# A change to a kernel

A Trainium2 kernel in Tile. Each change is traced through the code before it is run; then its result is given, and at the end why.

## The inputs

From the reference program:

~~~python
kernel_name = 'mk_adaln_attn_ffn_d2_seqx_r4_682ef0'
~~~

The reference program's inputs, by name, type and shape:

~~~text
x: float32 [2, 1024, 256]
cond_8: float32 [2, 8]
L0_cond_weight: float32 [8, 256, 256]
L0_cond_mask: float32 [256, 256]
L0_cond_bias: float32 [256]
L0_attn_wq: float32 [2, 256, 128]
L0_attn_wk: float32 [2, 256, 128]
L0_attn_wv: float32 [2, 256, 128]
L0_attn_wo: float32 [256, 256]
L0_cond2_W_up: float32 [8, 512, 256]
L0_cond2_b_up: float32 [8, 512]
L0_cond2_W_gate: float32 [8, 512, 256]
L0_cond2_b_gate: float32 [8, 512]
L0_cond2_W_down: float32 [8, 256, 512]
L0_cond2_b_down: float32 [8, 256]
L0_ffn_Wg: float32 [8, 256]
L0_ffn_W1: float32 [8, 256, 1024]
L0_ffn_W2: float32 [8, 512, 256]
L1_cond_skill_gate: float32 [8, 256, 1024]
L1_cond_skill_up: float32 [8, 256, 1024]
L1_cond_skill_down: float32 [8, 1024, 256]
L1_cond_shared_gate: float32 [256, 1024]
L1_cond_shared_up: float32 [256, 1024]
L1_cond_shared_down: float32 [1024, 256]
L1_attn_Wg: float32 [256, 256]
L1_attn_bg: float32 [256]
L1_attn_Wc: float32 [256, 256]
L1_attn_bc: float32 [256]
L1_cond2_W_base: float32 [256, 256]
L1_cond2_b_base: float32 [256]
L1_cond2_As: float32 [8, 16, 256]
L1_cond2_Bs: float32 [8, 256, 16]
L1_ffn_W1: float32 [1024, 256]
L1_ffn_b1: float32 [1024]
L1_ffn_W2: float32 [256, 1024]
L1_ffn_b2: float32 [256]
~~~

## The kernel

This version passes the check below. Parts that the changes do not touch are left out, as marked.

~~~python
from contextlib import ExitStack
import numpy as np
import concourse.bass as bass
import concourse.tile as tile
from concourse import mybir
from concourse.masks import make_identity
F32 = mybir.dt.float32
F16 = mybir.dt.float16
BF = mybir.dt.bfloat16
U32 = mybir.dt.uint32
AF = mybir.ActivationFunctionType
ALU = mybir.AluOpType
AX = mybir.AxisListType
PSUM = bass.MemoryType.PSUM
DRAM = bass.MemoryType.DRAM
P = 128
NT = 2048
TC = 4
CW = 512
E = 8
CAP = 640
NSC = 9216
def body(tc, A, out, dbg=None):
    nc = tc.nc
    act, dve, pool, pe = nc.scalar, nc.vector, nc.gpsimd, nc.tensor
    def opn(name, **kw):
        es = ExitStack()
        return es, es.enter_context(tc.tile_pool(name=name, bufs=1, reuse_waits="tile", **kw))
# ... lines 29 to 31 left out
    dp = s_dp.enter_context(tc.tile_pool(name="dp", bufs=1, space=DRAM))
    s_pt, pt = opn("pt", space=PSUM)
    s_ps, pss = opn("pss", space=PSUM)
    s_b0, lb0 = opn("lb0", side="left")
    s_b1, lb1 = opn("lb1", side="left")
# ... lines 37 to 39 left out
    def dump(name, ap):
        if dbg is not None and name in dbg:
            nc.sync.dma_start(dbg[name], ap)
    PT = [pt, 3]
    def psum(name, shape=(P, CW), dt=F32):
        return PT[0].tile(list(shape), dt, tag="t", name=name, bufs=PT[1])
    def mm3(ps, terms, start=True, stop=True):
        n = len(terms)
        for i, (wh, wl, ah, al) in enumerate(terms):
            pe.matmul(ps, lhsT=wh, rhs=ah, start=start and i == 0, stop=False)
            pe.matmul(ps, lhsT=wl, rhs=ah, start=False, stop=False)
        for i, (wh, wl, ah, al) in enumerate(terms):
            pe.matmul(ps, lhsT=wh, rhs=al, start=False, stop=stop and i == n - 1)
    def raw_tile(name):
        return wp.tile([P, 1024], F32, tag="raw", name=name, bufs=4)
    def pair_tile(p, tag, name, bufs):
        return p.tile([P, 2, 2, CW], F16, tag=tag, name=name, bufs=bufs)
    def split_w(hi, lo, src, scale, eng=None):
        if eng is pool:
            pool.tensor_scalar_mul(src, src, scale)
            act.copy(hi, src)
            pool.tensor_tensor(lo, src, hi, ALU.subtract)
            return
        act.activation(hi, src, AF.Copy, scale=scale)
        dve.scalar_tensor_tensor(lo, src, scale, hi, ALU.mult, ALU.subtract)
    def split_ps(dst, m, ps, bias=None, scale=1.0, cols=slice(0, CW)):
        hi, lo = dst[:, m, 0, cols], dst[:, m, 1, cols]
        if bias is not None:
            act.activation(hi, ps, AF.Identity, bias=bias)
            dve.scalar_tensor_tensor(lo, ps, bias, hi, ALU.add, ALU.subtract)
        else:
            act.activation(hi, ps, AF.Copy, scale=scale)
            dve.scalar_tensor_tensor(lo, ps, scale, hi, ALU.mult, ALU.subtract)
    def split_sb(dst, m, src, eng=None, cols=slice(0, CW)):
        act.copy(dst[:, m, 0, cols], src)
        (eng or dve).tensor_tensor(dst[:, m, 1, cols], src, dst[:, m, 0, cols], ALU.subtract)
    fl = lambda a: a.rearrange("p k o -> p (k o)")
    condbc = cp.tile([P, 2, E], F32, name="condbc")
    nc.sync.dma_start(fl(condbc), A["cond"].rearrange("b g -> (b g)").partition_broadcast(P))
    xres = []
    for t in range(TC):
        x_t = cp.tile([P, 2, CW], F32, name=f"xres{t}")
        xres.append(x_t)
    wraw = []
    for g2 in range(4):
        r = raw_tile(f"wc{g2}")
        for i in range(2):
            nc.sync.dma_start(
                r[:, i * 512:(i + 1) * 512], A["wc"][:, g2 * 1024 + i * 512:g2 * 1024 + (i + 1) * 512])
        wraw.append(r)
    qr0 = la1.tile([P, 1024], F32, tag="pf", name="qr0", bufs=2)
    qr1 = la1.tile([P, 1024], F32, tag="pf", name="qr1", bufs=2)
# ... lines 92 to 94 left out
    pb = cp.tile([P, 18], F32, name="pb")
# ... lines 96 to 98 left out
    rope = la2.tile([P, 3, 8, 32], F32, name="rope")
# ... lines 100 to 102 left out
    ident = cp.tile([P, P], F32, name="ident")
    make_identity(nc, ident)
    identb = cp.tile([P, P], BF, name="identb")
    pool.tensor_copy(identb, ident)
    cmask = cp.tile([P, P], BF, name="cmask")
    pool.memset(cmask, 0.0)
    pool.affine_select(out=cmask, in_=cmask, pattern=[[-1, P]], compare_op=ALU.is_ge,
                       fill=-1e30, base=0, channel_multiplier=1)
    tri = cp.tile([P, P], BF, name="tri")
    pool.memset(tri, 1.0)
    pool.affine_select(out=tri, in_=tri, pattern=[[1, P]], compare_op=ALU.is_gt,
                       fill=0.0, base=0, channel_multiplier=-1)
    c64 = cp.tile([64, P], F16, name="c64")
    pool.memset(c64, 64.0)
    onesb = cp.tile([P, P], BF, name="onesb")
    pool.memset(onesb, 1.0)
    zero = cp.tile([P, 256], F16, name="zero")
    pool.memset(zero, 0.0)
    xe = dp.tile([NSC, 512], F16, name="xe")
    eo = dp.tile([E * CAP, 256], F32, name="eo")
    zrow = xe[0:E * CAP].rearrange("(e p n) (g f) -> e p (n g) f", e=E, p=P, g=2)
    def zero_init(e):
        nc.sync.dma_start(zrow[e], zero.unsqueeze(1).to_broadcast([P, 2 * CAP // P, 256]))
    wb = []
    wt0 = la1.tile([P, 1024], F32, tag="ph", name="wt0", bufs=3)
    wt1 = la1.tile([P, 1024], F32, tag="ph", name="wt1", bufs=3)
    def w_bot(b):
        h = la2.tile([P, 2, 256], F16, name=f"wbh{b}")
        l = la2.tile([P, 2, 256], F16, name=f"wbl{b}")
        for k in range(2):
            acc = wt0[:, b * 512 + k * 256:b * 512 + (k + 1) * 256]
            for g in range(E):
                src = wraw[g // 2][:, (g % 2) * 512 + k * 256:(g % 2) * 512 + (k + 1) * 256]
                y = condbc[:, b, g:g + 1]
                if b == 0 and (k == 0 or g > 4):
                    if g == 0:
                        dve.tensor_scalar(acc, src, y, None, ALU.mult)
                    else:
                        dve.scalar_tensor_tensor(acc, src, y, acc, ALU.mult, ALU.add)
                elif g == 0:
                    act.activation(acc, src, AF.Copy, scale=y)
                else:
                    tmp = wt1[:, (g % 4) * 256:(g % 4 + 1) * 256]
                    act.activation(tmp, src, AF.Copy, scale=y)
                    pool.tensor_tensor(acc, acc, tmp, ALU.add)
        for k in range(2):
            acc = wt0[:, b * 512 + k * 256:b * 512 + (k + 1) * 256]
            dve.scalar_tensor_tensor(acc, acc, 32.0, qr0[:, k * 256:(k + 1) * 256], ALU.mult, ALU.mult)
            act.copy(h[:, k], acc)
            dve.tensor_tensor(l[:, k], acc, h[:, k], ALU.subtract)
        wb.append((h, l))
    w_bot(0)
    bs = cp.tile([P, 18], F32, name="bs")
    act.mul(bs[:, 0:2], pb[:, 0:2], 32.0)
    act.mul(bs[:, 2:4], pb[:, 2:4], 0.5)
    act.mul(bs[:, 6:8], pb[:, 6:8], 64.0)
    wqh = la2.tile([P, 2, 768], F16, name="wqh")
    wql = la2.tile([P, 2, 768], F16, name="wql")
    split_w(wqh[:, 0, 0:512], wql[:, 0, 0:512], qr0[:, 512:1024], 16.0)
    split_w(wqh[:, 0, 512:768], wql[:, 0, 512:768], qr1[:, 0:256], 16.0)
    split_w(wqh[:, 1], wql[:, 1], qr1[:, 256:1024], 16.0)
    QK, VS, OS, PO, MX, LT = {}, {}, {}, {}, {}, [None]
    x1s = [None] * TC
    SQ = (0,3)
    LQ = []
    def qkv(t):
        b, j = t // 2, t % 2
        if j == 0:
            QK[b] = la1.tile([P, 4, 2, 1024], F16, tag="qk", name=f"qk{b}", bufs=2)
            VS[b] = la1.tile([P, 8, 2, 256], F16, tag="vs", name=f"vs{b}", bufs=2)
        xs = pair_tile(la2, "x0", f"x0s{t}", 1)
        for m in range(2):
            split_sb(xs, m, xres[t][:, m], dve if t == 0 else pool)
        hs = pair_tile(la2, "hs", f"hs{t}", 2)
        for mo in range(2):
            ps = psum(f"pc{t}{mo}")
            osl = slice(mo * P, (mo + 1) * P)
            h, l = wb[b]
            mm3(ps, [(h[:, k, osl], l[:, k, osl], xs[:, k, 0], xs[:, k, 1]) for k in range(2)])
            split_ps(hs, mo, ps, bias=bs[:, mo:mo + 1])
        dump(f"hs{t}", hs)
        vs = VS[b]
        for tb in range(4):
            kc = 4 * j + tb
            tsl = slice(tb * P, (tb + 1) * P)
            hp_ = [(hs[:, k, 0, tsl], hs[:, k, 1, tsl]) for k in range(2)]
            big = pss.tile([P, 1024], F32, tag="s", name=f"pa{t}{tb}", bufs=2) if t in SQ and tb % 2 else None
            ps = psum(f"pq{t}{tb}") if big is None else big[:, 0:CW]
            mm3(ps, [(*hp_[k], wqh[:, k, 0:512], wql[:, k, 0:512]) for k in range(2)])
            pv = ps.rearrange("p (h d) -> p h d", h=4)
            pr = pv[:, :, 0:64].rearrange("p h (e i) -> p h e i", e=2)
            ra = la2.tile([P, 4, 2, 32], F32, tag="ra", name="ra", bufs=2)
            rb = la2.tile([P, 4, 2, 32], F32, tag="rb", name="rb", bufs=2)
            cs_ = rope[:, 0, kc].unsqueeze(1).unsqueeze(1).to_broadcast([P, 4, 2, 32])
            sn_ = rope[:, 1:3, kc].unsqueeze(1).to_broadcast([P, 4, 2, 32])
            dve.tensor_tensor(ra, pr, cs_, ALU.mult)
            dve.tensor_tensor(rb, pr[:, :, ::-1, :], sn_, ALU.mult)
            lp_ = pool.tensor_tensor(ra, ra, rb, ALU.add)
            qh = la2.tile([P, 4, 2, P], F16, tag="qh", name="qh", bufs=2)
            rv = ra.rearrange("p h e i -> p h (e i)")
            act.copy(qh[:, :, 0, 0:64], rv)
            pool.tensor_tensor(qh[:, :, 1, 0:64], rv, qh[:, :, 0, 0:64], ALU.subtract)
            act.activation(qh[:, :, 0, 64:128], pv[:, :, 64:128], AF.Copy, scale=1.0 / 64)
            dve.scalar_tensor_tensor(qh[:, :, 1, 64:128], pv[:, :, 64:128], 1.0 / 64, qh[:, :, 0, 64:128], ALU.mult, ALU.subtract)
            tr = nc.sync.dma_start_transpose(QK[b].rearrange("p a l t -> p (a l) t")[:, :, kc * P:(kc + 1) * P],
                                        qh.rearrange("p h l d -> p (h l d)"))
            LT[0] = tr = tr.ins
            if t < 2:
                with tc.issue_after(tr):
                    zero_init(4 * t + tb)
            ps = psum(f"pv{t}{tb}", (P, 256)) if big is None else big[:, CW:CW + 256]
            mm3(ps, [(*hp_[k], wqh[:, k, 512:768], wql[:, k, 512:768]) for k in range(2)])
            LQ[:] = [lp_.ins, act.activation(vs[:, kc, 0], ps, AF.Copy, scale=1.0 / 64).ins]
            dve.scalar_tensor_tensor(vs[:, kc, 1], ps, 1.0 / 64, vs[:, kc, 0], ALU.mult, ALU.subtract)
    SC = 1.0 / (64.0 * 128.0)
    LN256 = 5.545177444479562
    def att_scores(b, qt, heads):
        nk = (qt + 1) * P
        nh = len(heads)
        qsl = slice(qt * P, (qt + 1) * P)
        s = pss.tile([P, 1024], F32, tag="s", name=f"s{b}{qt}{heads[0]}", bufs=2)
        for i, hd in enumerate(heads):
            qs, ks = QK[b][:, hd], QK[b][:, 2 + hd]
            for c0 in range(0, nk, CW):
                c1 = min(nk, c0 + CW)
# ... lines 228 to 234 left out
        if heads[0] == 0:
            MX[b, qt] = la1.tile([P, 4, 2], F32, tag="mx", name=f"mx{b}{qt}", bufs=4)
        mx = MX[b, qt]
        h0 = heads[0]
        if nh == 2:
            dve.tensor_reduce(mx[:, 0], s.rearrange("p (h n) -> p h n", h=2)[:, :, 0:nk], AX.X, ALU.max)
        else:
            dve.tensor_reduce(mx[:, 0, h0:h0 + 1], s[:, 0:nk], AX.X, ALU.max)
        dve.tensor_scalar(mx[:, 1, h0:h0 + nh], mx[:, 0, h0:h0 + nh], -SC, LN256, ALU.mult, ALU.add)
        pf = la1.tile([P, 1024], F32, tag="pf", name="pf", bufs=2)
        ph = la1.tile([P, 2048], F16, tag="ph", name="ph", bufs=3)
        phv = ph[:, 0:nh * 2 * nk].rearrange("p (h l n) -> p h l n", h=nh, l=2)
        pfv = pf[:, 0:nh * nk].rearrange("p (h n) -> p h n", h=nh)
        for i, hd in enumerate(heads):
            act.activation(pfv[:, i], s[:, i * CW:i * CW + nk], AF.Exp, bias=mx[:, 1, hd:hd + 1], scale=SC,
                           accum_out=mx[:, 2, hd:hd + 1])
        act.copy(phv[:, :, 0], pfv)
        half = 0 if nh * nk < 512 else (nk * 5 // 8 // 32 * 32 if nh == 1 else nk // 2)
        if half:
            dve.tensor_tensor(phv[:, :, 1, 0:half], pfv[:, :, 0:half], phv[:, :, 0, 0:half], ALU.subtract)
        pool.tensor_tensor(phv[:, :, 1, half:nk], pfv[:, :, half:nk], phv[:, :, 0, half:nk], ALU.subtract)
        pT = la1.tile([P, 16, P], F16, tag="pT", name="pT", bufs=3)
        nc.sync.dma_start_transpose(pT[:, 0:nh * 2 * (qt + 1)], ph[:, 0:nh * 2 * nk])
        return pT
    def att_out(b, qt, heads, pT):
        vs = VS[b]
        if (b, qt // 4) not in OS:
            OS[b, qt // 4] = pair_tile(la1, "os", f"os{b}{qt // 4}", 2)
        if heads[0] == 0:
            PO[b, qt] = pss.tile([P, 2, P], F32, tag="o", name=f"po{b}{qt}", bufs=1)
        po = PO[b, qt]
        n = qt + 1
        for i, hd in enumerate(heads):
            vsl = slice(hd * P, (hd + 1) * P)
            o = i * 2 * n
            mm3(po[:, hd], [(pT[:, o + kc], pT[:, o + n + kc], vs[:, kc, 0, vsl], vs[:, kc, 1, vsl]) for kc in range(n)])
        if heads[-1] == 1:
            mx = MX[b, qt]
            dve.reciprocal(mx[:, 3], mx[:, 2])
            on = la1.tile([P, 2, P], F32, tag="on", name=f"on{b}{qt}", bufs=1)
            oq = la1.tile([P, 2, 2, P], F16, tag="oq", name=f"oq{b}{qt}", bufs=2)
# ... lines 276 to 280 left out
    def att_proj(b, j, cols):
        t = 2 * b + j
        os_ = OS[b, j]
        if x1s[t] is None:
            x1s[t] = pair_tile(lb[b], "x1", f"x1s{t}", 2)
        for mo in range(2):
            ps = pss.tile([P, CW], F32, tag="o", name=f"pw{t}{mo}{cols.start}", bufs=1)[:, cols]
            osl = slice(mo * P, (mo + 1) * P)
            mm3(ps, [(woh[:, k, osl], wol[:, k, osl], os_[:, k, 0, cols], os_[:, k, 1, cols]) for k in range(2)])
            xr = xres[t][:, mo, cols]
            dve.scalar_tensor_tensor(xr, ps, 1.0 / 128, xr, ALU.mult, ALU.add)
            split_sb(x1s[t], mo, xr, cols=cols)
        if cols.stop == CW:
            dump(f"x1_{t}", xres[t])
    def attention(b, order, lag=2):
# ... lines 296 to 298 left out
        pts = {}
        for i in range(len(seq) + lag):
            if i < len(seq):
                pts[i] = att_scores(b, *seq[i])
            if i >= lag:
                qt, heads = seq[i - lag]
                att_out(b, qt, heads, pts.pop(i - lag))
                if heads[-1] == 1:
                    j, r4 = qt // 4, qt % 4
                    if (b, j) == (1, 1):
                        if r4 % 2:
                            att_proj(b, j, slice((r4 - 1) * P, (r4 + 1) * P))
                    elif r4 == 3:
                        att_proj(b, j, slice(0, CW))
    qkv(0)
    lq0 = LQ[:]
    w_bot(1)
    qkv(1)
    r = raw_tile("rwo")
    woh = la1.tile([P, 2, 256], F16, name="woh")
    wol = la1.tile([P, 2, 256], F16, name="wol")
    with tc.issue_after(LT[0]):
        nc.sync.dma_start(r[:, 0:512], A["wo"])
    split_w(fl(woh), fl(wol), r[:, 0:512], 16.0)
    lt1 = LT[0]
    attention(0, range(8))
    qkv(2)
    qkv(3)
    s_a2.close()
    s_c2, hp = opn("hp", side="left")
    WgT = cp.tile([P, 2, E], F32, name="WgT")
    nc.sync.dma_start(WgT, A["WgT"])
    iota8 = cp.tile([P, E], F32, name="iota8")
    nc.sync.dma_start(iota8, A["iota8"].partition_broadcast(P))
    trash = cp.tile([P, 2, 16], F32, name="trash")
    nc.sync.dma_start(trash, A["trash"])
    gidx = cp.tile([P, 2, 16], U32, name="gidx")
    gates = cp.tile([P, 2, 16], F32, name="gates")
    cum = cp.tile([P, 17, E], BF, name="cum")
    dve.memset(cum[:, 0], 0.0)
    scat = []
    c2w = {}
    CE = (dve,pool)
    def c2_weights(b):
        lp = lb[b]
        r = nc.sync.value_load(cix[0:1, b, 0:1], min_val=0, max_val=7)
        bpk = lp.tile([P, 266], F32, name=f"bpk{b}")
        nc.sync.dma_start(bpk, A["bpk"][bass.ds(r, 1)].rearrange("o p f -> p (o f)"))
        wsp = lp.tile([P, 4096], F16, name=f"c2w{b}")
        wdn_hi = lp.tile([P, 4, 264], F16, name=f"wdnh{b}")
        wdn_lo = lp.tile([P, 4, 264], F16, name=f"wdnl{b}")
        for c in range(4):
            rw = raw_tile(f"c2r{b}{c}")
            nc.sync.dma_start(rw, A["c2"][bass.ds(r, 1), :, c * 1024:(c + 1) * 1024].rearrange("o p f -> p (o f)"))
            if c < 2:
                split_w(wsp[:, c * 2048:c * 2048 + 1024], wsp[:, c * 2048 + 1024:(c + 1) * 2048], rw, 64.0, CE[b])
            elif c == 2:
                split_w(wdn_hi[:, :, 0:256], wdn_lo[:, :, 0:256], rw.rearrange("p (k o) -> p k o", k=4), 64.0, CE[b])
            else:
                pm = psum(f"pm{b}", (P, 4, E))
                for hc in range(4):
                    for k in range(2):
                        pe.matmul(pm[:, hc], lhsT=rw[:, k * 512 + hc * P:k * 512 + (hc + 1) * P], rhs=WgT[:, k],
                                  start=k == 0, stop=k == 1)
                split_w(wdn_hi[:, :, 256:264], wdn_lo[:, :, 256:264], pm, 64.0)
        bdx = raw_tile(f"bdx{b}")
        brow = bdx[:, 512:776]
        dve.tensor_scalar_mul(brow[:, 0:256], bpk[:, 10:266], 64.0)
        bdk = bdx[:, 0:256].rearrange("p (k m) -> p k m", k=2)
        dve.tensor_copy(bdk, bpk[:, 8:10].unsqueeze(2).to_broadcast([P, 2, P]))
        pl = psum(f"pl{b}", (P, E))
        for k in range(2):
            pe.matmul(pl, lhsT=bdk[:, k], rhs=WgT[:, k], start=k == 0, stop=k == 1)
        dve.tensor_scalar_mul(brow[:, 256:264], pl, 64.0)
        bw = lp.tile([64, 264], F16, name=f"bw{b}")
        dve.memset(bw, 0.0)
        act.copy(bw[0:1], brow[0:1])
        act.copy(bw[32:33], brow[32:33])
        dve.tensor_tensor(bw[32:33], brow[32:33], bw[32:33], ALU.subtract)
        bx = lp.tile([P, 12], F32, name=f"bx{b}")
        dve.tensor_scalar_mul(bx[:, 0:8], bpk[:, 0:8], 64.0)
        dve.tensor_scalar_mul(bx[:, 8:12], bpk[:, 0:4], 0.5)
        c2w[b] = (wsp, wdn_hi, wdn_lo, bw, bx)
    def route(t, b0, nb, zt, lg, ps):
        jb = 4 * t + b0
        jsl = slice(jb, jb + nb)
        rp = (hp, hp, cp)[t] if t < 3 else lw
        lm = rp.tile([P, nb, E], F32, tag=f"lm{max(t, 1)}", name=f"lm{jb}", bufs=2)
        li = hp.tile([P, nb, E], U32, tag="li", name="li", bufs=2)
        for i in range(nb):
            dve.max(lm[:, i], lg[b0 + i])
            dve.max_index(li[:, i], lm[:, i], lg[b0 + i])
        lf = rp.tile([P, 2, nb], F32, tag=f"lf{max(t, 1)}", name=f"lf{jb}", bufs=2)
        dve.tensor_copy(lf, li[:, :, 0:2].rearrange("p t k -> p k t"))
        oh = hp.tile([P, 2, nb, E], F32, tag="oh", name="oh", bufs=2)
        dve.tensor_tensor(oh, iota8.unsqueeze(1).unsqueeze(1).to_broadcast([P, 2, nb, E]),
                          lf.unsqueeze(3).to_broadcast([P, 2, nb, E]), ALU.is_equal)
        sel = hp.tile([P, nb, E], BF, tag="sel", name="sel", bufs=2)
        dve.tensor_tensor(sel, oh[:, 0], oh[:, 1], ALU.add)
        pp = ps[:, 264:264 + nb * E].rearrange("p (t e) -> p t e", e=E)
        pe.matmul(pp, lhsT=onesb, rhs=cum[:, jb].unsqueeze(1).to_broadcast([P, nb, E]), start=True, stop=False)
        pe.matmul(pp, lhsT=tri, rhs=sel, start=False, stop=nb == 1)
        for i in range(nb - 1):
            pe.matmul(pp[:, i + 1:nb], lhsT=onesb, rhs=sel[:, i].unsqueeze(1).to_broadcast([P, nb - 1 - i, E]),
                      start=False, stop=i == nb - 2)
        for i in range(nb):
            dve.tensor_tensor(cum[:, jb + i + 1], cum[:, jb + i], sel[:, i], ALU.add)
        base = hp.tile([P, 2, nb], F32, tag="base", name="base", bufs=2)
        dve.tensor_scalar_mul(base, lf, float(CAP))
        dve.tensor_tensor(oh, oh, pp.unsqueeze(1).to_broadcast([P, 2, nb, E]), ALU.mult)
        pos = rp.tile([P, 2, nb], F32, tag=f"pos{max(t, 1)}", name=f"pos{jb}", bufs=2)
        dve.tensor_reduce(pos, oh, AX.X, ALU.add)
        ia = hp.tile([P, 2, nb], F32, tag="ia", name="ia", bufs=2)
        ib = hp.tile([P, 2, nb], F32, tag="ib", name="ib", bufs=2)
        dve.scalar_tensor_tensor(ib, pos, float(CAP) - 0.5, trash[:, :, jsl], ALU.is_gt, ALU.mult)
        dve.scalar_tensor_tensor(ia, pos, float(CAP), base, ALU.min, ALU.add)
        sidx = rp.tile([P, 2, nb], U32, tag=f"sidx{max(t, 1)}", name=f"sidx{jb}", bufs=2)
        RT[:] = [dve.tensor_tensor(sidx, ia, ib, ALU.max).ins]
        for i in range(nb):
            for k in range(2):
                ins = pool.indirect_dma_start(out=xe, out_offset=bass.IndirectOffsetOnAxis(ap=sidx[:, k, i:i + 1], axis=0),
                                              in_=zt[b0 + i].rearrange("p a d -> p (a d)"), in_offset=None)
                for q in scat:
                    tc.declare_no_dep(ins.ins, q.ins, reason="disjoint rows")
                scat.append(ins)
        def rest():
            rq = hp if t < 2 else lw
            keep = rq.tile([P, 2, nb], F32, tag=f"keep{t // 2}", name="keep", bufs=2)
            dve.tensor_scalar(keep, pos, float(CAP) - 0.5, None, ALU.is_lt)
            dve.tensor_scalar(pos, pos, float(CAP - 1), None, ALU.min)
            gi = rq.tile([P, 2, nb], F32, tag=f"gi{t // 2}", name="gi", bufs=2)
            dve.tensor_scalar(gi, lf, -384.0, 3584.0, ALU.mult, ALU.add)
            dve.scalar_tensor_tensor(gi, pos, 511.5, gi, ALU.is_gt, ALU.mult)
            dve.scalar_tensor_tensor(pos, lf, 512.0, pos, ALU.mult, ALU.add)
            dve.tensor_tensor(gidx[:, :, jsl], gi, pos, ALU.add)
            gd = rq.tile([P, 2, nb], F32, tag=f"gd{t // 2}", name="gd", bufs=2)
            dve.tensor_tensor(gd[:, 1], lm[:, :, 1], lm[:, :, 0], ALU.subtract)
            act.activation(gd[:, 1], gd[:, 1], AF.Exp, scale=1.0 / 4096)
            dve.tensor_scalar_add(gd[:, 0], gd[:, 1], 1.0)
            dve.reciprocal(gd[:, 0], gd[:, 0])
# ... lines 439 to 443 left out
    def moe_weights(e):
        if e % 6 < 2:
            if not mx3:
                mx3.extend(lw.tile([P, 2, 2, 1024], F16, tag=f"ex0{i}", name=f"mx{i}") for i in range(3))
            w2 = mx3[2 * (e % 6)]
            chunks = [w2[:, 0], w2[:, 1], mx3[1][:, e % 6]]
        else:
            wsp = mp.tile([P, 3, 2, 1024], F16, tag="ws", name=f"mw{e}", bufs=4)
# ... lines 452 to 454 left out
        def load(c):
            rw = raw_tile(f"mr{e}{c}")
            nc.sync.dma_start(rw, A["moe"][e, :, c * 1024:(c + 1) * 1024])
            raws.append(rw)
        def split(c):
            split_w(chunks[c][:, 0], chunks[c][:, 1], raws[c], 64.0)
# ... lines 461 to 463 left out
    cmx = cp.tile([P, 2, E], F32, name="cmx")
    cix = cp.tile([P, 2, E], U32, name="cix")
    rwx = cp.tile([P, 2, E], F32, name="rwx")
    rsum = cp.tile([P, 2, 1], F32, name="rsum")
    rmx = cp.tile([P, 2, E], F32, name="rmx")
    rix = cp.tile([P, 2, E], U32, name="rix")
    wsum = cp.tile([P, 2, 1], F32, name="wsum")
    we = cp.tile([P, 2, 2], F32, name="we")
    wex = cp.tile([P, 2, 2], F32, name="wex")
    for b in range(2):
        dve.max(cmx[:, b], condbc[:, b])
        dve.max_index(cix[:, b], cmx[:, b], condbc[:, b])
    dve.tensor_tensor(rwx, condbc, cmx[:, :, 0:1].to_broadcast([P, 2, E]), ALU.subtract)
    act.activation(rwx, rwx, AF.Exp)
    dve.tensor_reduce(rsum, rwx, AX.X, ALU.add)
    dve.reciprocal(rsum, rsum)
    dve.tensor_tensor(rwx, rwx, rsum.to_broadcast([P, 2, E]), ALU.mult)
    for b in range(2):
        dve.max(rmx[:, b], rwx[:, b])
        dve.max_index(rix[:, b], rmx[:, b], rwx[:, b])
    dve.tensor_reduce(wsum, rmx[:, :, 0:2], AX.X, ALU.add)
    dve.reciprocal(wsum, wsum)
    dve.tensor_tensor(we, rmx[:, :, 0:2], wsum.to_broadcast([P, 2, 2]), ALU.mult)
    dve.tensor_scalar_mul(wex, we, 1.0 / 12.0)
    dve.scalar_tensor_tensor(we, we, 1.0 - 1.0 / 12.0, wex, ALU.mult, ALU.add)
    dve.tensor_scalar_mul(we, we, 64.0)
    hids, PZ, RT, ZA = {}, [None], [], []
    def c2_up(t, cols=slice(0, CW)):
        wsp, _, _, _, bx = c2w[t // 2]
        n = cols.stop - cols.start
        if t not in hids:
            hids[t] = hp.tile([P, 4, 2, CW], F16, tag="hid", name=f"hid{t}", bufs=2)
        hid = hids[t]
        for hc in range(4):
            pu, pg = psum(f"pu{t}{hc}", (P, n)), psum(f"pg{t}{hc}", (P, n))
            for ps, base in ((pu, 0), (pg, 2048)):
                mm3(ps, [(wsp[:, base + k * 512 + hc * P:base + k * 512 + (hc + 1) * P],
                          wsp[:, base + 1024 + k * 512 + hc * P:base + 1024 + k * 512 + (hc + 1) * P],
                          x1s[t][:, k, 0, cols], x1s[t][:, k, 1, cols]) for k in range(2)])
            th = hp.tile([P, CW], F32, tag="silu", name="silu", bufs=2)[:, 0:n]
            us = hp.tile([P, CW], F32, tag="us", name="us", bufs=2)[:, 0:n]
            act.activation(th, pu, AF.Tanh, bias=bx[:, 8 + hc:9 + hc], scale=1.0 / 128)
            act.activation(us, pu, AF.Identity, bias=bx[:, hc:hc + 1])
            dve.scalar_tensor_tensor(th, th, 1.0, us, ALU.add, ALU.mult)
            dve.scalar_tensor_tensor(th, pg, bx[:, 4 + hc:5 + hc], th, ALU.add, ALU.mult)
            act.activation(hid[:, hc, 0, cols], th, AF.Copy, scale=1.0 / 128)
            dve.scalar_tensor_tensor(hid[:, hc, 1, cols], th, 1.0 / 128, hid[:, hc, 0, cols], ALU.mult, ALU.subtract)
    def c2_down(t, blocks):
        _, wdn_hi, wdn_lo, bw, _ = c2w[t // 2]
        hid = hids[t]
        if blocks[0] == 0:
            hids[t, "z"] = ({}, {})
        zt, lg = hids[t, "z"]
        nb = 1 if t < 2 else 2
        zp = hp if t < 3 else PZ[0]
        for tb in blocks[::2]:
            z = zp.tile([P, 2, 2, 256], F16, tag="zt", name=f"zt{t}{tb}", bufs=3)
            if t < 2:
                pss_ = [psum(f"pz{t}{tb + i}").unsqueeze(1) for i in range(2)]
            else:
                pss_ = [pss.tile([P, 2, CW], F32, tag="s", name=f"pz{t}{tb}", bufs=2)]
            for j, ps in enumerate(pss_):
                for i in range(nb):
                    tsl = slice((tb + j + i) * P, (tb + j + i + 1) * P)
                    pe.matmul(ps[:, i, 0:264], lhsT=c64, rhs=bw, start=True, stop=False)
                    mm3(ps[:, i, 0:264], [(hid[:, hc, 0, tsl], hid[:, hc, 1, tsl], wdn_hi[:, hc], wdn_lo[:, hc])
                                          for hc in range(4)], start=False)
                js = slice(j, j + nb)
                ZA[:] = [act.activation(z[:, js, 0], ps[:, :, 0:256], AF.Copy, scale=1.0 / 64).ins]
                dve.scalar_tensor_tensor(z[:, js, 1], ps[:, :, 0:256], 1.0 / 64, z[:, js, 0], ALU.mult, ALU.subtract)
                for i in range(nb):
                    zt[tb + j + i] = z[:, j + i]
                    lg[tb + j + i] = ps[:, i, 256:264]
        def go():
            with tc.high_priority():
                return route(t, blocks[0], len(blocks), zt, lg, ps[:, nb - 1])
        return go
    with tc.issue_after(lt1):
# ... lines 542 to 545 left out
    with tc.issue_after(LT[0]):
        c2_weights(1)
    c2_down(0, [0, 1, 2, 3])()()
    c2_down(1, [0, 1, 2, 3])()()
    c2_up(2)
    rests = [c2_down(2, [0, 1])(), c2_down(2, [2, 3])()]
    s_a1.close()
    s_zp, PZ[0] = opn("zp", side="left")
    s_lw, lw = opn("lw", side="right")
    s_xb, xb = opn("xb", side="right")
    split0 = moe_weights(0)
    lor = raw_tile("lor")
    nc.sync.dma_start(lor, A["lora"])
    c2_up(3, slice(0, 256))
    c2_up(3, slice(256, 512))
    rests.append(c2_down(3, [0, 1])())
    rests.append(c2_down(3, [2, 3])())
    with tc.issue_after(RT[0]), tc.issue_after(ZA[0]):
        for c in range(3):
            split0(c)
    s_ps.close()
    s_pt.close()
    s_pt, pt = opn("pt2", space=PSUM)
    PT[:] = [pt, 4]
    s_pa, pa = opn("pa", space=PSUM)
    s_zp.close()
    s_c2.close()
    s_b1.close()
    s_b0.close()
    def load_mlp(name, src, dscale, pl_, tag):
        ws = []
        for hf in range(3):
            w = pl_.tile([P, 2, 2, 1024], F16, tag=f"{tag}{hf}", name=f"{name}{hf}")
            ws.append(w)
            def go(hf=hf, w=w):
                for c in range(2):
                    rw = raw_tile(f"{name}r{hf}{c}")
                    nc.sync.dma_start(rw, src((2 * hf + c) * 1024))
                    sc_ = 64.0 if (hf < 2 or dscale is None) else dscale
                    split_w(w[:, c, 0], w[:, c, 1], rw, sc_)
            yield go
        return ws
    def start_mlp(*a):
        g = load_mlp(*a)
        gos = []
        while True:
            try:
                gos.append(next(g))
            except StopIteration as st:
                return st.value, gos
    def load_ex(b, k):
        r = nc.sync.value_load(rix[0:1, b, k:k + 1], min_val=0, max_val=7)
        return start_mlp(f"ex{b}{k}", lambda o: A["l1"][bass.ds(r, 1), :, o:o + 1024].rearrange("o p f -> p (o f)"),
                         we[:, b, k:k + 1], lw if k == 0 else gp, f"ex{k}")
# ... lines 600 to 603 left out
    def prep_gru():
        for nm in ("mWg", "mWc"):
            rw = raw_tile("r" + nm)
            nc.sync.dma_start(rw[:, 0:512], A[nm])
            h = lw.tile([P, 2, 256], F16, name=nm + "h")
            l = lw.tile([P, 2, 256], F16, name=nm + "l")
            split_w(fl(h), fl(l), rw[:, 0:512], 16.0)
            wgc[nm] = (h, l)
    def prep_lora():
        wrow = lw.tile([P, 2], F32, name="wrow")
        nc.sync.dma_start(wrow, A["condr"])
        for b in range(2):
            bw = lw.tile([P, 256], F32, tag="bw", name=f"bw{b}")
# ... lines 617 to 620 left out
            wf = raw_tile(f"wf{b}")
            dve.tensor_tensor(wf[:, 0:512], lor[:, 512:1024], fl(ps), ALU.add)
            h = lw.tile([P, 2, 256], F16, name=f"weh{b}")
            l = lw.tile([P, 2, 256], F16, name=f"wel{b}")
            split_w(fl(h), fl(l), wf[:, 0:512], 64.0)
            weff.append((h, l))
    ones = lw.tile([P, P], F32, name="ones")
    pool.memset(ones, 1.0)
    tst = {}
    def tern_sum(i):
        nm = ("fW1", "fW2")[i]
        tw = lw.tile([P, 2048], F16, name="t" + nm)
        st = lw.tile([P, 8], F32, name=f"st{i}")
        rws = []
        tst[i] = (tw, st, rws)
        for c in range(2):
            rw = raw_tile(f"rt{i}{c}")
            nc.sync.dma_start(rw, A[nm][:, c * 1024:(c + 1) * 1024])
            dve.tensor_reduce(st[:, c:c + 1], rw, AX.X, ALU.add, apply_absolute_value=True)
            rws.append(rw)
        dve.tensor_tensor(st[:, 2:3], st[:, 0:1], st[:, 1:2], ALU.add)
    def tern_round(i):
        tw, st, rws = tst[i]
        ps = psum(f"pst{i}", (P, 1))
        pe.matmul(ps, lhsT=ones, rhs=st[:, 2:3], start=True, stop=True)
        dve.tensor_scalar(st[:, 3:4], ps, 1.0 / 262144, 1e-8, ALU.mult, ALU.max)
        dve.tensor_scalar_mul(st[:, 4:5], st[:, 3:4], 0.5)
        dve.tensor_scalar_mul(st[:, 5:6], st[:, 3:4], -0.5)
        for c in range(2):
            tsl = slice(c * 1024, (c + 1) * 1024)
            dve.tensor_scalar(tw[:, tsl], rws[c], st[:, 5:6], None, ALU.is_lt)
            dve.scalar_tensor_tensor(tw[:, tsl], rws[c], st[:, 4:5], tw[:, tsl], ALU.is_gt, ALU.subtract)
        tern.append(tw)
    with tc.issue_after(RT[0]):
        prep_lora()
    todo = rests + todo[:2] + [prep_gru] + todo[2:] + [lambda: tern_sum(0), lambda: tern_round(0), lambda: tern_sum(1), lambda: tern_round(1)]
    s_mo, mp = opn("mo", side="left")
    NL = 5
    def moe_load(e, s0, n, tag):
        xt = mp.tile([P, 4, n], F16, tag="xt" + tag, name=f"xt{e}{tag}", bufs=2)
        rows = xe[e * CAP + s0:e * CAP + s0 + n]
        nc.sync.dma_start_transpose(xt, rows)
        return xt
    LD, LG = [], []
    def moe_run(e, xt, s0, n, tag, extra=None, mid=None):
        wsp = mw[e]
        hh = mp.tile([P, 4, 2, n], F16, tag="hh" + tag, name=f"hh{e}{tag}", bufs=2)
        for hc in range(4):
            pi, pg = psum(f"mi{e}{tag}{hc}", (P, n)), psum(f"mg{e}{tag}{hc}", (P, n))
            for ps, off in ((pi, hc * P), (pg, 512 + hc * P)):
                mm3(ps, [(wsp[k][:, 0, off:off + P], wsp[k][:, 1, off:off + P],
                          xt[:, k], xt[:, 2 + k]) for k in range(2)])
            g = mp.tile([P, n], F32, tag="mgel", name="mgel", bufs=3)
            ia_ = act.activation(g, pi, AF.Gelu, scale=1.0 / 4096)
            id_ = dve.tensor_tensor(g, g, pg, ALU.mult)
            LG[:] = [act.copy(hh[:, hc, 0], g).ins]
            LD[:] = [(pool if tag == "a" else dve).tensor_tensor(hh[:, hc, 1], g, hh[:, hc, 0], ALU.subtract).ins]
            if extra is not None and hc < 3:
                with tc.issue_after(ia_.ins), tc.issue_after(id_.ins):
                    extra(hc)
        if mid is not None:
            mid(0)
        for s5 in range(n // P):
            ps = pa.tile([P, 256], F32, tag="acc", name=f"me{e}{tag}{s5}", bufs=4)
            ssl = slice(s5 * P, (s5 + 1) * P)
            mm3(ps, [(hh[:, hc, 0, ssl], hh[:, hc, 1, ssl],
                      wsp[2][:, 0, hc * 256:(hc + 1) * 256],
                      wsp[2][:, 1, hc * 256:(hc + 1) * 256]) for hc in range(4)])
            eb = xb.tile([P, 256], F32, tag="eb", name=f"eb{e}{tag}{s5}", bufs=3)
            act.activation(eb, ps, AF.Copy, scale=2.0 ** -18)
            r0 = e * CW + s5 * P if tag == "a" else E * CW + e * P
            nc.sync.dma_start(eo[r0:r0 + P], eb)
# ... lines 693 to 717 left out
    def gather(t):
        for tb in range(4):
            jb = 4 * t + tb
            gt = xb.tile([P, 2, 256], F32, tag="gt", name=f"gt{jb}", bufs=4)
            for k in range(2):
                pool.indirect_dma_start(out=gt[:, k], out_offset=None, in_=eo[0:E * CW] if t == 0 else eo,
                                        in_offset=bass.IndirectOffsetOnAxis(ap=gidx[:, k, jb:jb + 1], axis=0))
            cts[jb] = gt
    def weigh(jb):
        gt = cts[jb]
        dve.tensor_scalar(gt[:, 0], gt[:, 0], gates[:, 0, jb:jb + 1], None, ALU.mult)
        dve.scalar_tensor_tensor(gt[:, 0], gt[:, 1], gates[:, 1, jb:jb + 1], gt[:, 0], ALU.mult, ALU.add)
    def combine(t):
        xs = pair_tile(xb, "x2", f"x2s{t}", 2)
        for tb in range(4):
            jb = 4 * t + tb
            ct = cts.pop(jb)[:, 0]
            ps = psum(f"pt{jb}", (P, 2, P))
            for m in range(2):
                pe.transpose(ps[:, m], ct[:, m * P:(m + 1) * P], ident)
            bsl = slice(tb * P, (tb + 1) * P)
            dve.tensor_tensor(xres[t][:, :, bsl], xres[t][:, :, bsl], ps, ALU.add)
        for m in range(2):
            split_sb(xs, m, xres[t][:, m])
        x2s[t] = xs
        dump(f"x2_{t}", xres[t])
    for i, e in enumerate(range(E - NL, E)):
# ... lines 745 to 748 left out
        if NL - 3 <= i < NL - 1:
            with tc.issue_after(LD[0]):
                for jb in range(2):
                    weigh(2 * (i - NL + 3) + jb)
    with tc.issue_after(LG[0]):
        act.preload_act_table(AF.Gelu_apprx_tanh)
# ... lines 755 to 758 left out
    LAG = 2
    def l1_steps(t, mlps):
# ... lines 761 to 763 left out
        def up(i):
            if i == 0:
                st["acc"] = [pa.tile([P, CW], F32, tag="acc", name=f"ac{t}{mo}", bufs=4) for mo in range(2)]
# ... lines 767 to 772 left out
            g = gp.tile([P, CW], F32, tag="lgel", name="lgel", bufs=3)
            ia_ = act.activation(g, pg, AF.Gelu_apprx_tanh, scale=1.0 / 64)
            id_ = dve.tensor_tensor(g, g, pu, ALU.mult)
            GL[:] = [ia_.ins, id_.ins]
            hl = gp.tile([P, 2, CW], F16, tag="lhl", name="lhl", bufs=4)
            act.copy(hl[:, 0], g)
            dve.tensor_tensor(hl[:, 1], g, hl[:, 0], ALU.subtract)
            st[i] = hl
        def down(i):
            mi, hc = seq[i]
            w = mlps[mi][2]
            hl = st.pop(i)
            dsl = [slice((hc % 4) * 256 + mo * P, (hc % 4) * 256 + (mo + 1) * P) for mo in range(2)]
            n = len(seq)
            for mo in range(2):
                pe.matmul(st["acc"][mo], lhsT=w[:, hc // 4, 0, dsl[mo]], rhs=hl[:, 0], start=i == 0, stop=False)
                pe.matmul(st["acc"][mo], lhsT=w[:, hc // 4, 1, dsl[mo]], rhs=hl[:, 0], start=False, stop=False)
            for mo in range(2):
                pe.matmul(st["acc"][mo], lhsT=w[:, hc // 4, 0, dsl[mo]], rhs=hl[:, 1], start=False, stop=i == n - 1)
        def step(i):
            if i < len(seq):
                up(i)
            if i >= LAG:
                down(i - LAG)
        return [lambda i=i: step(i) for i in range(len(seq) + LAG)], st
    last = {}
    GL = []
    def gru(t, accs):
        cs = pair_tile(gp, "act", f"cs{t}", 5)
        for mo in range(2):
            split_ps(cs, mo, accs[mo], scale=1.0 / 64)
        dump(f"cs{t}", cs)
        x3 = pair_tile(gp, "act", f"x3s{t}", 5)
        lc = gp.tile([P, 2], F32, tag="lc", name=f"lc{t}", bufs=2)
        for mo in range(2):
# ... lines 808 to 812 left out
            ga = gp.tile([P, CW], F32, tag="ga", name="ga", bufs=2)
            ca = gp.tile([P, CW], F32, tag="ca", name="ca", bufs=2)
            act.activation(ga, pg, AF.Tanh, bias=bs[:, 2 + mo:3 + mo], scale=1.0 / 2048)
            act.activation(ca, pc, AF.Tanh, bias=pb[:, 4 + mo:5 + mo], scale=1.0 / 1024)
            dve.tensor_scalar(ga, ga, 0.5, 0.5, ALU.mult, ALU.add)
            init = 0.0 if t % 2 == 0 else last[t - 1][:, mo:mo + 1]
            hn = gp.tile([P, CW], F32, tag="hn", name="hn", bufs=2)
            dve.tensor_tensor_scan(hn, ga, ca, init, ALU.mult, ALU.add)
            if t % 2 == 0:
                dve.tensor_copy(lc[:, mo:mo + 1], hn[:, CW - 1:CW])
            dve.tensor_tensor(xres[t][:, mo], xres[t][:, mo], hn, ALU.add)
            split_sb(x3, mo, xres[t][:, mo])
        last[t] = lc
        dump(f"x3_{t}", xres[t])
        return x3
    def lora(t, x3):
        ys = pair_tile(gp, "act", f"ys{t}", 5)
        wh, wl = weff[t // 2]
        for mo in range(2):
            osl = slice(mo * P, (mo + 1) * P)
            ps = psum(f"py{t}{mo}")
            mm3(ps, [(wh[:, k, osl], wl[:, k, osl], x3[:, k, 0], x3[:, k, 1]) for k in range(2)])
            split_ps(ys, mo, ps, bias=bs[:, 6 + mo:7 + mo])
        dump(f"ys{t}", ys)
        return ys
    def ffn_steps(t, ys):
        tw1, tw2 = tern
        st = {}
        def step(i):
            if i == 0:
                st["acc"] = [pa.tile([P, CW], F32, tag="acc", name=f"af{t}{mo}", bufs=4) for mo in range(2)]
            accs = st["acc"]
            if i < 8:
                fc = i
                ps = psum(f"pf{t}{fc}")
                for hl_ in range(2):
                    for k in range(2):
                        pe.matmul(ps, lhsT=tw1[:, k * 1024 + fc * P:k * 1024 + (fc + 1) * P], rhs=ys[:, k, hl_],
                                  start=k == 0 and hl_ == 0, stop=k == 1 and hl_ == 1)
                g = gp.tile([P, CW], F32, tag="lgel", name="fgel", bufs=3)
                act.activation(g, ps, AF.Gelu, bias=pb[:, 8 + fc:9 + fc], scale=1.0 / 64)
                hl = gp.tile([P, 2, CW], F16, tag="lhl", name="fhl", bufs=4)
                act.copy(hl[:, 0], g)
                dve.tensor_tensor(hl[:, 1], g, hl[:, 0], ALU.subtract)
                st[fc] = hl
            if i >= LAG:
                fc = i - LAG
                hl = st.pop(fc)
                tail = t == TC - 1 and i == 7 + LAG
                for hl_, mo in ((0, 0), (1, 0), (0, 1), (1, 1)) if tail else ((0, 0), (0, 1), (1, 0), (1, 1)):
                    pe.matmul(accs[mo], lhsT=tw2[:, fc * 256 + mo * P:fc * 256 + (mo + 1) * P], rhs=hl[:, hl_],
                              start=fc == 0 and hl_ == 0, stop=fc == 7 and hl_ == 1)
            if i == 7 + LAG:
                for mo in range(2):
                    ot = gp.tile([P, CW], F32, tag="ot", name="ot", bufs=2)
                    n = 256 if tail and mo else CW
                    for c in range(0, CW, n):
                        dve.scalar_tensor_tensor(ot[:, c:c + n], accs[mo][:, c:c + n], pb[:, 16 + mo:17 + mo],
                                                 xres[t][:, mo, c:c + n], ALU.add, ALU.add)
                        nc.sync.dma_start(out[:, mo, t * CW + c:t * CW + c + n], ot[:, c:c + n])
        return [lambda i=i: step(i) for i in range(8 + LAG)]
# ... lines 874 to 918 left out
def layout(inp):
    f = lambda n: np.asarray(inp[n])
    c = np.ascontiguousarray
    A = {}
    def kmaj(w, k):
        return w.reshape(k, P, -1).transpose(1, 0, 2).reshape(P, -1)
# ... lines 925 to 938 left out
    def km(w, k):
        e = w.shape[0]
        return w.reshape(e, k, P, -1).transpose(0, 2, 1, 3).reshape(e, P, -1)
# ... lines 942 to 968 left out
def kernel(**inputs):
    import concourse.bacc as bacc
    from concourse.bass_utils import run_bass_kernel_spmd
    arrays = layout(inputs)
    nc = bacc.Bacc("TRN2", target_bir_lowering=False, num_devices=1)
    A = {k: nc.dram_tensor(k, v.shape, mybir.dt.from_np(v.dtype), kind="ExternalInput").ap() for k, v in arrays.items()}
    out = nc.dram_tensor("out", (P, 2, NT), F32, kind="ExternalOutput").ap()
    with tile.TileContext(nc, schedule_with_timeline_sim=True) as tc:
        body(tc, A, out)
    r = run_bass_kernel_spmd(nc, [arrays], core_ids=[0])
    o = np.asarray(r.results[0]["out"])
    return np.ascontiguousarray(o.transpose(2, 1, 0).reshape(2, 1024, 256))
~~~

## The check

Each version is built for the chip and then run in the instruction-level simulator with its race detector on. The run must end, and the outputs must be finite and agree with the reference within bounds. A version can fail by a data race, a semaphore race, a deadlock, NaN or inf, wrong values, a read of memory that it has not written, or a refusal by the build. The simulator fills memory that was never written with NaN and refuses most reads of bytes that still belong to an earlier tile. Tile gives a tile its slot at its first write; tiles of one tag take their slots in the order in which the code first writes them, while other ready work may be reordered; a deadlock over slots is found when the kernel is built. The race detector takes semaphore waits and drains, with what follows from them, as order. Queue order serves between TensorE's matmuls and transposes, except in the row-tile case below; on another engine it does not order a compute instruction's write after an earlier compute instruction's read, whatever the distance. It also counts as data races, when nothing orders them, two engines on one PSUM bank and 32-partition quadrant, reads included; two matmuls from different row tiles of one tiling mode into one bank and quadrant; and two Pool instructions in which different Q7 cores both read or both write the same 16 partitions, the cores being counted from each operand's start partition. A wait on an engine's compute instruction covers its earlier compute instructions. Most reads of SBUF or PSUM bytes last written under another tensor's name are refused, padding included.

## Change 1, to the kernel above

~~~diff
--- before.py
+++ after.py
@@ -514,14 +514,14 @@
         if blocks[0] == 0:
             hids[t, "z"] = ({}, {})
         zt, lg = hids[t, "z"]
-        nb = 1 if t < 2 else 2
+        nb = 1 if t < 2 else len(blocks)
         zp = hp if t < 3 else PZ[0]
         for tb in blocks[::2]:
-            z = zp.tile([P, 2, 2, 256], F16, tag="zt", name=f"zt{t}{tb}", bufs=3)
+            z = zp.tile([P, 2, 2, 256], F16, tag="zt", name=f"zt{t}{tb}", bufs=4 if t == 3 else 3)
             if t < 2:
                 pss_ = [psum(f"pz{t}{tb + i}").unsqueeze(1) for i in range(2)]
             else:
-                pss_ = [pss.tile([P, 2, CW], F32, tag="s", name=f"pz{t}{tb}", bufs=2)]
+                pss_ = [pss.tile([P, 2, CW], F32, tag="s", name=f"pz{t}{tb}", bufs=2)[:, 0:nb]]
             for j, ps in enumerate(pss_):
                 for i in range(nb):
                     tsl = slice((tb + j + i) * P, (tb + j + i + 1) * P)
@@ -559,7 +559,8 @@
     c2_up(3, slice(0, 256))
     c2_up(3, slice(256, 512))
     rests.append(c2_down(3, [0, 1])())
-    rests.append(c2_down(3, [2, 3])())
+    rests.append(c2_down(3, [2])())
+    rests.append(c2_down(3, [3])())
     with tc.issue_after(RT[0]), tc.issue_after(ZA[0]):
         for c in range(3):
             split0(c)
~~~

### Trace

1. Hunks in order.
   - `nb = 1 if t < 2 else len(blocks)`: the number of blocks per PSUM tile, so 1 for `[2]` and `[3]`.
   - `zt` takes `bufs=4` when t == 3 (pool `zp`).
   - `pss.tile([P, 2, CW], ...)[:, 0:nb]`: the PSUM tile of tag "s" is sliced.
   - `c2_down(3, [2, 3])` becomes `c2_down(3, [2])` and `c2_down(3, [3])`. This adds one more `route` call for t = 3, and one more entry in `rests`.

2. Shapes for `[2]`. The loop `blocks[::2]` gives tb = 2, and `ps` is [P, 1, 512]. With j = 0 and i = 0, tsl is 256:384 and the 264 columns stay in one bank. `js = slice(0, 1)`, so `z[:, js, 0]` and `ps[:, :, 0:256]` are both [P, 1, 256]. `zt[2]` and `lg[2]` are set. `[3]` behaves alike with tb = 3, tsl 384:512. For t = 2, len(blocks) is 2 as before. The unwritten second half of `z` is read by nobody: `zt[b0 + i]` is only `z[:, 0]`. This closes.

3. `go` passes `ps[:, nb - 1]`, which is `ps[:, 0]`. In `route`, nb = 1 and `pp` is columns 264:272, beside the logits at 256:264. The `onesb` matmul starts, and the `tri` matmul stops on `stop=nb == 1`; the inner loop runs zero times. By the Trainium skill's PSUM page, a first matmul clears written-bits over the bank but not data, and the logits' group has already ended, so they survive. This closes.

4. `cum`: jb = 12 with nb = 2 writes cum 13 and 14; jb = 14 writes 15; jb = 15 reads 15 and writes 16. The tile has 17 entries. `jsl` is 14:15 and then 15:16, inside 16. This closes.

5. PSUM tag "s" has 2 slots. The tiles for t = 3 are pz30, pz32 and pz33. pz33 needs pz30 released. Its printed readers are the z split, `dve.max`, `max_index` and the `oh` multiply, all in the work traced before pz33. No cycle is seen there.

6. `zt` for t = 3: three tiles in four slots. Each is read last by its scatters, so it would release anyway. The slot grows by 2048 bytes per partition; the total cannot be formed.

7. Now the tags inside `route` for t = 3: `rp` is `lw`, with `lm3`, `lf3`, `pos3` and `sidx3`, all `bufs=2`. Before the change there were two tiles each, jb 12 and 14. Now there are three: 12, 14, 15. Question: does anything release the first before the third is written?
   - `sidx12` is read only by its scatters, so it releases.
   - `lm12` is read in `rest()` by `dve.tensor_tensor(gd[:, 1], lm[:, :, 1], lm[:, :, 0], ...)`; `lf12` by the `gi` line; `pos12` by `keep`. All are deferred.

8. When does that `rest` run? `rests.append(c2_down(3, [0, 1])())` only stores it. It is traced from `todo = rests + ...`, after route 15 has been traced. So `dve.max(lm[:, i], lg[b0 + i])` for jb = 15, the first write of `lm15`, needs the slot of `lm12`, which frees only after rest 12.

9. Could the scheduler simply lift rest 12 ahead? That rests on where `todo` is consumed; the calling lines of the expert loop are left out. The printed hook is `with tc.issue_after(ia_.ins), tc.issue_after(id_.ins): extra(hc)` in `moe_run`. Work traced there follows an expert's gelu (`ia_`) on ScalarE and its multiply (`id_`) on VectorE.

10. Following that edge: the multiply needs `pi` and `pg`, whose matmuls read `xt`, loaded by `dma_start_transpose(xt, rows)` from `xe`. That load follows the scatters into `xe`, including those of jb = 15, which read `sidx15`, computed from `lm15`. Also `split0` sits under `tc.issue_after(RT[0])`, where RT[0] is now the `sidx15` instruction. If rest 12 is traced in that hook, the ring is: lm15 waits for lm12's release, that for rest 12, that for an expert's multiply, that for scatter 15, that for lm15.

11. Other tags: `oh`, `sel`, `base`, `ia`, `ib` and `li` are consumed inside their own `route`. `keep1`, `gi1` and `gd1` are used in turn by successive rests. The cycle does not need them.

12. Forecast: the extra live routing state for t = 3 exceeds two slots while its release is deferred behind MoE work that depends on the blocked write. Shapes, PSUM use and indices trace clean, so a slot deadlock found at build is the first failure. What remains open is whether the unprinted consumer runs the rests outside the ordered hook, where ready work could be lifted and the version would pass.

Verdict before the run: it deadlocks (chance of passing: 10 in 100).

### Result

The version deadlocked.

~~~text
DeadlockException: Deadlock detected!
Tile lm15_3062 (needed by I-3064, InstMax from kernel.py::389) is waiting for a slot of tag 'lm3' of pool 'lw' (bufs=2); all of that tag's slots are held by lm12_2958, lm14_3015.
If the tiles on a line above must be live at the same time, raise bufs= for their tag or give some of them another tag.
  line 977, in kernel: with tile.TileContext(nc, schedule_with_timeline_sim=True) as tc:
~~~

## Trying a fix

Steps 7 to 10 found this fault: `lm15_3062`, written by I-3064, is the third `lm3` tile, and `lm12_2958` and `lm14_3015` fill `bufs=2` until their deferred `rest`. `lf3` and `pos3` are held alike, so all three tags need a third slot; printed readers let `sidx3` release.

~~~diff
--- before.py
+++ after.py
@@ -384,10 +384,10 @@
         jsl = slice(jb, jb + nb)
         rp = (hp, hp, cp)[t] if t < 3 else lw
-        lm = rp.tile([P, nb, E], F32, tag=f"lm{max(t, 1)}", name=f"lm{jb}", bufs=2)
+        lm = rp.tile([P, nb, E], F32, tag=f"lm{max(t, 1)}", name=f"lm{jb}", bufs=3 if t == 3 else 2)
         li = hp.tile([P, nb, E], U32, tag="li", name="li", bufs=2)
         for i in range(nb):
             dve.max(lm[:, i], lg[b0 + i])
             dve.max_index(li[:, i], lm[:, i], lg[b0 + i])
-        lf = rp.tile([P, 2, nb], F32, tag=f"lf{max(t, 1)}", name=f"lf{jb}", bufs=2)
+        lf = rp.tile([P, 2, nb], F32, tag=f"lf{max(t, 1)}", name=f"lf{jb}", bufs=3 if t == 3 else 2)
         dve.tensor_copy(lf, li[:, :, 0:2].rearrange("p t k -> p k t"))
         oh = hp.tile([P, 2, nb, E], F32, tag="oh", name="oh", bufs=2)
@@ -407,5 +407,5 @@
         dve.tensor_scalar_mul(base, lf, float(CAP))
         dve.tensor_tensor(oh, oh, pp.unsqueeze(1).to_broadcast([P, 2, nb, E]), ALU.mult)
-        pos = rp.tile([P, 2, nb], F32, tag=f"pos{max(t, 1)}", name=f"pos{jb}", bufs=2)
+        pos = rp.tile([P, 2, nb], F32, tag=f"pos{max(t, 1)}", name=f"pos{jb}", bufs=3 if t == 3 else 2)
         dve.tensor_reduce(pos, oh, AX.X, ALU.add)
         ia = hp.tile([P, 2, nb], F32, tag="ia", name="ia", bufs=2)
~~~

Three slots hold the tiles of jb 12, 14 and 15, so no route for t = 3 waits for a deferred `rest`. The new slots in `lw` hold 64, 16 and 16 bytes per partition before padding, which is small, though the pool total cannot be formed. The main risk is the fifth entry in `rests`: it shifts `todo` by one, and the lines that consume it are left out. That could leave an entry unrun or move raw-tile loads. Chance of passing: 77 in 100.

The patched version passed the check.

The pass confirms that third slots for `lm3`, `lf3` and `pos3` cure the fault and that the fifth entry in `rests` broke nothing the check sees; that risk was a guess at left-out lines. The patch adds no order, keeps the whole change and gives up only a little space in `lw`. Raising `lf3` and `pos3` is not proven by a run of its own, and the patched version was not run on a chip.

## Why change 1 failed

A tile's slot is free for the next tile of its tag only after the last use of the tile it holds; the message states this as a wait on the holders. When the release needs work that itself depends on the waiting write, no order exists. Before the change, t = 3 had two `route` calls, so `lm3`, `lf3` and `pos3` had as many slots as tiles, and a late `rest` blocked nothing.

On a chip. The build stops while the instructions are being ordered, so no program exists and nothing reaches a chip.

The trace in hindsight. Steps 7 and 8 decided it and hold. Steps 9 and 10 rest on the left-out consumer of `todo`. The deadlock settles step 12's doubt that the rests might be lifted in time; it does not show the exact ring. The pass of the patched version agrees with steps 2 to 6, and with step 7's reading that `sidx12` releases after its scatters, since `sidx3` stayed at `bufs=2`. No second fault showed.

To carry over. When a change adds a call that takes tiles, as by splitting one call into two, count the tiles of each tag that stay live until a deferred closure reads them, and compare that count with `bufs`, above all where the closure is traced after the last call.
